# A change to a kernel

A Trainium2 kernel in Tile for eight cores. Each change is traced through the code before it is run; then its result is given, and at the end why.

## The inputs

From the reference program:

~~~python
kernel_name = 'mk_seq_preln_d1_jaxref_r8_9f2772'
_drawn_inputs = setup_float32
def setup_float32(seed: int=0):
    np.random.seed(seed)
    _w = jnp.asarray
    def _L0_attn_setup():
        import jax, jax.numpy as jnp
        import numpy as np
        NUM_HEADS = 1
        LN_EPS = 1e-05
        key = jax.random.key(0)
        ks = jax.random.split(key, 4)
        B, L, D = (8, 512, 128)
        x = jax.random.normal(ks[0], (B, L, D), dtype=jnp.float32)
        qkv_w = jax.random.normal(ks[1], (3 * D, D), dtype=jnp.float32) * np.float32(np.sqrt(1.0 / D))
        qkv_b = jnp.zeros((3 * D,), dtype=jnp.float32)
        proj_w = jax.random.normal(ks[2], (D, D), dtype=jnp.float32) * np.float32(np.sqrt(1.0 / D))
        proj_b = jnp.zeros((D,), dtype=jnp.float32)
        return {'x': x, 'norm_w': jnp.ones((D,), dtype=jnp.float32), 'norm_b': jnp.zeros((D,), dtype=jnp.float32), 'qkv_w': qkv_w, 'qkv_b': qkv_b, 'proj_w': proj_w, 'proj_b': proj_b}
    _L0_attn_in = _L0_attn_setup()
    def _L0_ffn_setup():
        import jax, jax.numpy as jnp
        import numpy as np
        E, D, F = (8, 128, 512)
        B, S = (4, 256)
        def _layernorm(x, g, b, eps=1e-05):
            mu = jnp.mean(x, axis=-1, keepdims=True)
            var = jnp.var(x, axis=-1, keepdims=True)
            return (x - mu) * jax.lax.rsqrt(var + eps) * g + b
        key = jax.random.key(0)
        ks = jax.random.split(key, 5)
        return {'input_features': jax.random.normal(ks[0], (B, S, D), jnp.float32), 'centroids': jax.random.normal(ks[1], (E, D), jnp.float32) * 0.1, 'ln_g': jnp.ones((E, D), jnp.float32), 'ln_b': jnp.zeros((E, D), jnp.float32), 'w1': jax.random.normal(ks[2], (E, F, D), jnp.float32) * (1.0 / np.sqrt(D).astype(np.float32)), 'b1': jnp.zeros((E, F), jnp.float32), 'w2': jax.random.normal(ks[3], (E, D, F), jnp.float32) * (1.0 / np.sqrt(F).astype(np.float32)), 'b2': jnp.zeros((E, D), jnp.float32)}
    _L0_ffn_in = _L0_ffn_setup()
    _d = {'L0_attn_x': _L0_attn_in['x'], 'L0_attn_norm_w': _L0_attn_in['norm_w'], 'L0_attn_norm_b': _L0_attn_in['norm_b'], 'L0_attn_qkv_w': _L0_attn_in['qkv_w'], 'L0_attn_qkv_b': _L0_attn_in['qkv_b'], 'L0_attn_proj_w': _L0_attn_in['proj_w'], 'L0_attn_proj_b': _L0_attn_in['proj_b'], 'L0_ffn_centroids': _L0_ffn_in['centroids'], 'L0_ffn_ln_g': _L0_ffn_in['ln_g'], 'L0_ffn_ln_b': _L0_ffn_in['ln_b'], 'L0_ffn_w1': _L0_ffn_in['w1'], 'L0_ffn_b1': _L0_ffn_in['b1'], 'L0_ffn_w2': _L0_ffn_in['w2'], 'L0_ffn_b2': _L0_ffn_in['b2']}
    _x0 = _d['L0_attn_x']
    _d['L0_attn_x'] = jax.random.normal(jax.random.fold_in(jax.random.key(0), 1), (16, 256, 128), dtype=_x0.dtype)
    del _x0
    return _d
def setup_float32(seed=0):
    import zlib
    import numpy as np
    out = dict(_drawn_inputs(seed))
    spreads = {'L0_attn_norm_w': (1.0, 0.2),
     'L0_attn_norm_b': (0.0, 0.1),
     'L0_attn_qkv_b': (0.0, 0.1),
     'L0_attn_proj_b': (0.0, 0.1),
     'L0_ffn_ln_g': (1.0, 0.2),
     'L0_ffn_ln_b': (0.0, 0.41),
     'L0_ffn_b1': (0.0, 0.422),
     'L0_ffn_b2': (0.0, 0.305)}
    factors = {}
    for name, (base, spread) in spreads.items():
        noise = np.random.default_rng([zlib.crc32(name.encode()), seed]).standard_normal(out[name].shape)
        drawn = base * np.exp(spread * noise) if base else spread * noise
        out[name] = jnp.asarray(drawn.astype(out[name].dtype))
    for name, factor in factors.items():
        out[name] = (out[name] * factor).astype(out[name].dtype)
    return out
def setup_inputs():
    return {k: jnp.asarray(v).astype(jnp.bfloat16) for k, v in setup_float32(0).items()}
~~~

## The kernel

This version passes the check below.

~~~python
import math
import concourse.bass as bass
from concourse import mybir
from concourse.libnrt import PhysicalAddress
from concourse.replica_groups import get_dma_mask_from_physical, logical_to_physical_core_id
FP32 = mybir.dt.float32
BF16 = mybir.dt.bfloat16
FP16 = mybir.dt.float16
I16 = mybir.dt.int16
I32 = mybir.dt.int32
ACTF = mybir.ActivationFunctionType
ALU = mybir.AluOpType
AX = mybir.AxisListType
EPS = 1e-5
CAP = 64
ALLAX = ("core_a", "core_b", "hbm")
def input_shard_spec():
    return {
        "L0_attn_x": (ALLAX, None, None),
        "L0_ffn_ln_g": (ALLAX, None),
        "L0_ffn_ln_b": (ALLAX, None),
        "L0_ffn_w1": (ALLAX, None, None),
        "L0_ffn_b1": (ALLAX, None),
        "L0_ffn_w2": (ALLAX, None, None),
    }
def bf16(v):
    m, e = math.frexp(v)
    return math.ldexp(round(m * 256), e - 8)
def kernel(tc, ins, outs):
    nc = tc.nc
    out = outs[0]
    groups = [list(range(8))]
    x = ins["L0_attn_x"]
    ET = mybir.EngineType
    with (
        tc.sbuf_pool(name="sb", bufs=1) as sb,
        tc.psum_pool(name="ps", bufs=7) as ps,
        tc.psum_pool(name="psd", bufs=1) as psd,
        tc.manual_schedule(engines={ET.PE, ET.Activation, ET.DVE, ET.Pool}),
    ):
        def T(shape, dt, name):
            return sb.tile(shape, dt, name=name)
        def PS(dt=FP32):
            n = 512 if dt == FP32 else 1024
            return ps.tile([128, n], dt, name="ps", tag="ps")
        mm = nc.tensor.matmul
        tr = nc.tensor.transpose
        V, A, G = nc.vector, nc.scalar, nc.gpsimd
        xb = T([128, 4, 128], BF16, "xb")
        nc.sync.dma_start(
            out=xb[:].rearrange("p (n j) d -> p n j d", j=2),
            in_=x[:, :, :].rearrange("n (p j) d -> p n j d", j=2),
        )
        A.preload_act_table_set("natural_log_exp_and_others")
        wqkv = T([128, 3, 128], BF16, "wqkv")
        A.dma_start(out=wqkv[:], in_=ins["L0_attn_qkv_w"][:, :].rearrange("(c p) d -> p c d", p=128))
        def zeros(eng, t):
            eng.memset(t.bitcast(FP32), 0.0)
        def col(name, src, eng):
            t = T([128, 1], BF16, name)
            eng.dma_start(out=t[:], in_=src.rearrange("(p o) -> p o", o=1))
            return t
        def row0(name, src, n, eng):
            t = T([128, n], BF16, name)
            zeros(V, t[:])
            eng.dma_start(out=t[0:1, :], in_=src)
            return t
        nwc = col("nwc", ins["L0_attn_norm_w"][:], nc.sync)
        w1s = T([128, 4, 128], BF16, "w1s")
        A.dma_start(out=w1s[:], in_=ins["L0_ffn_w1"][0, :, :].rearrange("(p c) d -> p c d", c=4))
        nbc = col("nbc", ins["L0_attn_norm_b"][:], nc.sync)
        bqp = row0("bqp", ins["L0_attn_qkv_b"][:].rearrange("(o f) -> o f", o=1), 384, nc.sync)
        b1p = row0("b1p", ins["L0_ffn_b1"][:, :], 512, nc.sync)
        c8 = T([128, 128], BF16, "c8")
        zeros(V, c8[:])
        nc.sync.dma_start(out=c8[0:8, :], in_=ins["L0_ffn_centroids"][:, :])
        wp = T([128, 128], BF16, "wp")
        nc.sync.dma_start(out=wp[:], in_=ins["L0_attn_proj_w"][:, :])
        pbc = col("pbc", ins["L0_attn_proj_b"][:], nc.sync)
        w2s = T([128, 512], BF16, "w2s")
        nc.sync.dma_start(out=w2s[:], in_=ins["L0_ffn_w2"][0, :, :])
        b2q = T([128, 4, 128], BF16, "b2q")
        zeros(V, b2q[:])
        for i in range(4):
            nc.sync.dma_start(out=b2q[8 * i:8 * i + 8, i, :], in_=ins["L0_ffn_b2"][:, :])
        pid = nc.sync.partition_id()
        b2p = T([128, 1024], BF16, "b2p")
        ohT = T([128, 128], BF16, "ohT")
        ohs = T([128, 128], BF16, "ohs")
        ident = T([128, 128], BF16, "ident")
        zeros(G, ident[:])
        G.affine_select(out=ident[:], in_=ident[:], compare_op=ALU.not_equal, fill=1.0, base=0,
                        pattern=[[-1, 128]], channel_multiplier=1)
        idm = T([128, 128], FP16, "idm")
        zeros(G, idm[:])
        G.affine_select(out=idm[:], in_=idm[:], compare_op=ALU.not_equal, fill=1.0, base=-1,
                        pattern=[[-1, 128]], channel_multiplier=1)
        G.memset(idm[0:1, 0:127], -1.0)
        gc = col("gc", ins["L0_ffn_ln_g"][0, :], nc.gpsimd)
        lbc = col("lbc", ins["L0_ffn_ln_b"][0, :], nc.gpsimd)
        ones = T([128, 128], BF16, "ones")
        V.memset(ones[:], 1.0)
        e0 = T([128, 128], BF16, "e0")
        zeros(V, e0[:])
        V.memset(e0[0:1, :], 1.0)
        e127 = T([128, 128], BF16, "e127")
        zeros(V, e127[:])
        V.memset(e127[0:1, 127:128], 1.0)
        z = T([128, 4, 130], FP16, "z")
        V.memset(z[:, :, 128:129], 1.0)
        z2 = T([128, 4, 130], BF16, "z2")
        EPS2 = EPS * EPS / (1.0 + EPS)
        eps1 = T([128, 1], FP32, "eps1")
        V.memset(eps1[:], EPS)
        eps2 = T([128, 1], FP32, "eps2")
        V.memset(eps2[:], EPS2)
        epc = T([128, 1], BF16, "epc")
        root = (128 * EPS2) ** 0.5
        hi = bf16(root)
        V.memset(epc[:], 0.0)
        V.memset(epc[0:1, :], hi)
        V.memset(epc[32:33, :], bf16(root - hi))
        ex = T([128, 4, 1], FP32, "ex")
        V.memset(ex[:], -0.5)
        exh = T([128, 4, 1], FP32, "exh")
        V.memset(exh[:], 0.5)
        bpt = T([128, 128], FP16, "bpt")
        zeros(V, bpt[:])
        icm = T([128, 137], FP16, "icm")
        V.memset(icm[:, 136:137], 1.0 / 128)
        id16 = T([128, 128], FP16, "id16")
        utri = T([128, 128], BF16, "utri")
        off = T([128, 32], BF16, "off")
        iop = T([128, 4], FP32, "iop")
        iot = T([128, 8 * CAP], I16, "iot")
        res = [T([128, 4, 256], BF16, f"res{k}") for k in range(4)]
        scr = psd.tile([128, 512], FP32, name="scr", tag="scr")
        def keep_busy(k):
            for _ in range(k):
                mm(scr[:, 0:128], ident[:], ident[:], start=True, stop=True)
        def power(out, in0, eps, exponent, name, eng=G):
            t = T(list(in0.shape), FP32, name)
            eng.tensor_scalar(out=t[:], in0=in0, scalar1=eps, scalar2=None, op0=ALU.add)
            G.tensor_tensor(out=out, in0=t[:], in1=exponent, op=ALU.pow)
        keep_busy(20)
        st = T([128, 4, 6], FP32, "st")
        mv = T([128, 4, 2], FP32, "mv")
        s12 = T([128, 4, 1], FP32, "s12")
        r12 = T([128, 4, 1], FP32, "r12")
        r1 = T([128, 4, 1], FP32, "r1")
        nwf = T([128, 2], FP32, "nwf")
        ba = T([128, 128], FP16, "ba")
        be = T([128, 128], BF16, "be")
        rho = T([128, 4, 1], FP32, "rho")
        def half(n):
            return slice(2 * n, 2 * n + 2)
        def norm(i):
            V.tensor_scalar(out=z[:, i, 0:128], in0=xb[:, i, :], scalar1=mv[:, i, 0:1],
                            scalar2=r12[:, i, :], op0=ALU.subtract, op1=ALU.mult)
        def stats(i):
            V.bn_stats(out=st[:, i, :], in_=xb[:, i, :])
        def aggr(i):
            V.bn_aggr(out=mv[:, i, :], in_=st[:, i, :])
        lv = T([128, 4, 1], FP32, "lv")
        lw = T([128, 4, 1], FP32, "lw")
        def root(out, in_, t, bias, exponent):
            A.activation(out=t, in_=in_, func=ACTF.Ln, bias=bias)
            A.activation(out=out, in_=t, func=ACTF.Exp, scale=exponent)
        def rstd(n):
            root(r12[:, half(n), :], mv[:, half(n), 1:2], lv[:, half(n), :], eps2[:], -0.5)
        stats(0)
        stats(1)
        aggr(0)
        aggr(1)
        rstd(0)
        stats(2)
        stats(3)
        aggr(2)
        aggr(3)
        G.tensor_copy(out=nwf[:, 0:1], in_=nwc[:])
        V.tensor_scalar(out=ba[:, 0:127], in0=idm[:, 0:127], scalar1=nwf[:, 0:1], scalar2=None, op0=ALU.mult)
        G.tensor_copy(out=ba[:, 127:128], in_=nbc[:])
        norm(0)
        norm(1)
        G.tensor_copy(out=nwf[:, 1:2], in_=gc[:])
        G.tensor_copy(out=be[:, 127:128], in_=lbc[:])
        G.tensor_scalar(out=be[:, 0:127], in0=idm[:, 0:127], scalar1=nwf[:, 1:2], scalar2=None, op0=ALU.mult)
        G.iota(iot[:], pattern=[[1, 8 * CAP]], base=0, channel_multiplier=0)
        pt = PS(BF16)
        for c in range(3):
            tr(pt[:, c * 128:(c + 1) * 128], wqkv[:, c, :], ident[:])
        wT = T([128, 384], FP16, "wT")
        A.copy(out=wT[:, 0:256], in_=pt[:, 0:256])
        rstd(1)
        A.copy(out=wT[:, 256:384], in_=pt[:, 256:384])
        V.tensor_copy(out=id16[:], in_=ident[:])
        norm(2)
        norm(3)
        V.tensor_scalar(out=icm[:, 0:128], in0=id16[:], scalar1=-1.0 / 128, scalar2=None, op0=ALU.add)
        keep_busy(3)
        w1T = T([128, 512], BF16, "w1T")
        pq = PS()
        mm(pq[:, 0:256], e127[:], bqp[:, 0:256], start=True, stop=False)
        mm(pq[:, 0:256], ba[:], wT[:, 0:256], start=False, stop=True)
        wqk = T([128, 256], FP16, "wqk")
        wv = T([128, 128], FP16, "wv")
        g = T([128, 2, 128], FP16, "g")
        t1 = T([128, 2, 128], FP16, "t1")
        nmx = T([128, 2], FP32, "nmx")
        pr = T([128, 2, 128], FP16, "pr")
        sm = T([128, 2], FP32, "sm")
        wsend = T([128, 2, 512], BF16, "wsend")
        dg = T([128, 4, 128], FP16, "dg")
        zT = T([128, 512], FP16, "zT")
        wpa = T([128, 138], FP16, "wpa")
        cb = T([128, 8], FP16, "cb")
        pg = [PS(), PS()]
        def gram(n):
            for j in range(2):
                zi = z[:, 2 * n + j, 1:129]
                mm(pg[n][:, 0:128], zi, zi, start=j == 0, stop=j == 1)
        def score(n):
            mm(pg[n][:, 256:384], wqk[:, 0:128], t1[:, n, :], start=True, stop=True)
        def neg_max(n):
            V.tensor_reduce(out=nmx[:, n:n + 1], in_=pg[n][:, 256:384], axis=AX.X, op=ALU.max, negate=True)
        def expo(n):
            A.activation(out=pr[:, n, :], in_=pg[n][:, 256:384], func=ACTF.Exp,
                         bias=nmx[:, n:n + 1], scale=1.0, accum_out=sm[:, n:n + 1])
        wall = [T([128, 8, 512], BF16, f"wall{k}") for k in range(2)]
        weights = tc.collective(replica_groups=groups, shared_outs=[w[:] for w in wall], sems=2)
        cw = weights.__enter__()
        incs = []
        def send_weights(k):
            incs.append(cw.remote_dma_broadcast_einops(wall[k][:], wsend[:, k, :], remote_sem=cw.sems[k],
                                                       repeat="R p f -> S p R f"))
        A.copy(out=wqk[:], in_=pq[:, 0:256])
        gram(0)
        pt1 = [PS(BF16), PS(BF16)]
        for c in range(4):
            tr(pt1[c // 2][:, c % 2 * 128:(c % 2 + 1) * 128], w1s[:, c, :], ident[:])
        A.activation(out=g[:, 0, :], in_=pg[0][:, 0:128], func=ACTF.Copy, scale=1.0 / 16)
        A.copy(out=w1T[:, 0:256], in_=pt1[0][:, 0:256])
        A.activation(out=lw[:], in_=mv[:, :, 1:2], func=ACTF.Ln, bias=eps1[:])
        pc = PS()
        mm(pc[:, 0:128], c8[:], ident[:], start=True, stop=True)
        ct = T([128, 8], FP16, "ct")
        pw1 = [PS(), PS()]
        for h in range(2):
            mm(pw1[h][:, 0:256], e127[:], b1p[:].rearrange("o (p c) -> o c p", c=4)[:, 2 * h:2 * h + 2, :],
               start=True, stop=False)
        mm(pg[0][:, 128:256], g[:, 0, :], wqk[:, 128:256], start=True, stop=True)
        gram(1)
        V.tensor_copy(out=ct[:], in_=pc[:, 0:8])
        V.tensor_copy(out=w1T[:, 256:512], in_=pt1[1][:, 0:256])
        A.copy(out=t1[:, 0, :], in_=pg[0][:, 128:256])
        A.activation(out=r1[:], in_=lw[:], func=ACTF.Exp, scale=-0.5)
        mm(pc[:, 128:136], icm[:, 0:128], ct[:], start=True, stop=True)
        V.reciprocal(out=s12[:], in_=r12[:])
        V.tensor_scalar(out=g[:, 1, :], in0=pg[1][:, 0:128], scalar1=1.0 / 16, scalar2=None, op0=ALU.mult)
        for h in range(2):
            mm(pw1[h][:, 0:256], be[:], w1T[:, h * 256:(h + 1) * 256], start=False, stop=True)
        score(0)
        mm(pg[1][:, 128:256], g[:, 1, :], wqk[:, 128:256], start=True, stop=True)
        for h in range(2):
            A.copy(out=wsend[:, 0, h * 256:(h + 1) * 256], in_=pw1[h][:, 0:256])
        V.scalar_tensor_tensor(out=rho[:], in0=r1[:], scalar=1.0, in1=s12[:], op0=ALU.add, op1=ALU.mult)
        V.tensor_copy(out=icm[:, 128:136], in_=pc[:, 128:136])
        neg_max(0)
        V.tensor_copy(out=t1[:, 1, :], in_=pg[1][:, 128:256])
        G.tensor_copy(out=bpt[:, 127:128], in_=pbc[:])
        send_weights(0)
        def diag(i, eng):
            eng.tensor_scalar(out=dg[:, i, :], in0=id16[:], scalar1=rho[:, i, :], scalar2=None, op0=ALU.mult)
        diag(0, G)
        diag(1, G)
        pzw = PS(FP16)
        pz, pt2 = pzw[:, 0:512], pzw[:, 512:1024].bitcast(BF16)
        for i in range(4):
            tr(pz[:, i * 128:(i + 1) * 128], z[:, i, 1:129], id16[:])
        pp = PS()
        mm(pp[:, 0:137], wp[:], icm[:, 0:137], start=True, stop=True)
        mm(pp[:, 144:152], idm[:], icm[:, 128:136], start=True, stop=True)
        score(1)
        mm(pq[:, 256:384], bqp[:, 256:384], e127[:], start=True, stop=False)
        mm(pq[:, 256:384], wT[:, 256:384], ba[:], start=False, stop=True)
        expo(0)
        V.tensor_copy(out=cb[:], in_=pp[:, 144:152])
        V.tensor_copy(out=wpa[:, 0:137], in_=pp[:, 0:137])
        neg_max(1)
        V.reciprocal(out=sm[:, 0:1], in_=sm[:, 0:1])
        A.copy(out=wv[:], in_=pq[:, 256:384])
        w2v = w2s[:].rearrange("d (p c) -> d c p", c=4)
        for c in range(4):
            tr(pt2[:, c * 128:(c + 1) * 128], w2v[:, c, :], ident[:])
        keep_busy(4)
        expo(1)
        wps = T([128, 2, 138], FP16, "wps")
        u = T([128, 2, 138], FP16, "u")
        m = T([128, 2, 138], FP16, "m")
        zc = T([128, 4, 8], FP32, "zc")
        pu = pg
        pm = [PS(), PS()]
        po = [PS(), PS()]
        pov = [p[:].rearrange("p (j f) -> p j f", j=2) for p in po]
        def own(n):
            for j in range(2):
                mm(pov[n][:, j, 128:129], ones[:], epc[:], start=j == 0, stop=False)
            for j in range(2):
                mm(pov[n][:, j, 0:128], dg[:, 2 * n + j, :], z[:, 2 * n + j, 0:128], start=False, stop=False)
        def attend(n):
            if n == 1:
                V.reciprocal(out=sm[:, n:n + 1], in_=sm[:, n:n + 1])
            V.tensor_scalar(out=wps[:, n, 0:137], in0=wpa[:, 0:137], scalar1=sm[:, n:n + 1], scalar2=None,
                            op0=ALU.mult)
            mm(pu[n][:, 0:137], pr[:, n, :], wps[:, n, 0:137], start=True, stop=True)
        def scores8(n, evac):
            for i in (2 * n, 2 * n + 1):
                mm(pp[:, 160 + 8 * i:168 + 8 * i], zT[:, i * 128:(i + 1) * 128], cb[:], start=True, stop=True)
            if evac:
                zc_evac(n)
        def zc_evac(n):
            V.tensor_tensor(out=zc[:, half(n), :],
                            in0=pp[:, 160 + 16 * n:176 + 16 * n].rearrange("p (i e) -> p i e", i=2),
                            in1=rho[:, half(n), :].to_broadcast([128, 2, 8]), op=ALU.mult)
        def mix(n):
            mm(pm[n][:, 0:137], wv[:], u[:, n, 0:137], start=False, stop=True)
        attend(0)
        for n in range(2):
            mm(pm[n][:, 0:137], bpt[:], icm[:, 0:137], start=True, stop=False)
        keep_busy(2)
        diag(2, V)
        A.copy(out=u[:, 0, 0:137], in_=pu[0][:, 0:137])
        A.copy(out=zT[:, 0:256], in_=pz[:, 0:256])
        A.copy(out=zT[:, 256:512], in_=pz[:, 256:512])
        own(0)
        mix(0)
        attend(1)
        diag(3, V)
        own(1)
        scores8(0, False)
        A.copy(out=u[:, 1, 0:137], in_=pu[1][:, 0:137])
        A.copy(out=wsend[:, 1, :], in_=pt2[:, 0:512])
        V.tensor_copy(out=m[:, 0, 0:137], in_=pm[0][:, 0:137])
        zc_evac(0)
        pa = [p[:, 256:384] for p in pm]
        pav = [p[:, 0:32].rearrange("p (j f) -> p j f", j=2) for p in pa]
        def affinity(n):
            for i in (2 * n, 2 * n + 1):
                mm(pav[n][:, i % 2, 0:9], zT[:, i * 128:(i + 1) * 128], m[:, n, 128:137], start=True, stop=True)
        def stream(n):
            for i in (2 * n, 2 * n + 1):
                mm(pov[n][:, i % 2, 0:128], zT[:, i * 128:(i + 1) * 128], m[:, n, 0:128], start=False, stop=i % 2 == 1)
        affinity(0)
        mix(1)
        A.copy(out=m[:, 1, 0:137], in_=pm[1][:, 0:137])
        stream(0)
        scores8(1, False)
        keep_busy(5)
        affinity(1)
        stream(1)
        G.affine_select(out=utri[:], in_=ones[:], compare_op=ALU.is_gt, fill=0.0, base=0,
                        pattern=[[1, 128]], channel_multiplier=-1)
        G.iota(off[:, 0:16].rearrange("p (j e) -> p j e", j=2), pattern=[[0, 2], [CAP, 8]], base=0,
               channel_multiplier=0, allow_small_or_imprecise_dtypes=True)
        G.iota(off[:, 16:32].rearrange("p (j k q) -> p j k q", j=2, q=2), pattern=[[0, 2], [2 * CAP, 4], [-CAP, 2]],
               base=CAP, channel_multiplier=0, allow_small_or_imprecise_dtypes=True)
        G.iota(iop[:], pattern=[[2 * CAP, 4]], base=0, channel_multiplier=1, allow_small_or_imprecise_dtypes=True)
        zeros(G, ohs[:])
        send_weights(1)
        aff = T([128, 4, 8], FP32, "aff")
        mx = T([128, 4, 1], FP32, "mx")
        oh = T([128, 4, 8], BF16, "oh")
        sl = T([128, 4, 8], FP32, "sl")
        slot = T([128, 4, 1], FP32, "slot")
        slh = T([128, 4, 1], FP16, "slh")
        P = T([128, 4, 8 * CAP], BF16, "P")
        v2 = T([128, 4, 1], FP32, "v2")
        junk = T([128, 4, 130], BF16, "junk")
        m2 = T([128, 4, 1], FP32, "m2")
        sbc = T([128, 512], FP16, "sbc")
        yf = T([128, 4, 128], FP32, "yf")
        def r_aff(n):
            V.tensor_tensor(out=aff[:, half(n), :], in0=pav[n][:, :, 0:8], in1=zc[:, half(n), :], op=ALU.add)
        def r_max(n):
            V.tensor_reduce(out=mx[:, half(n), :], in_=aff[:, half(n), :], axis=AX.X, op=ALU.max)
        def r_hot(n):
            V.tensor_tensor(out=oh[:, half(n), :], in0=aff[:, half(n), :],
                            in1=mx[:, half(n), :].to_broadcast([128, 2, 8]), op=ALU.is_equal)
            mm(pa[n][:, 64:80], e0[:], off[:, 16 * n:16 * n + 16], start=True, stop=False)
            mm(pa[n][:, 64:80], utri[:], oh[:, half(n), :].rearrange("p i e -> p (i e)"), start=False, stop=False)
            mm(pa[n][:, 72:80], ones[:], oh[:, 2 * n, :], start=False, stop=True)
        def r_mean(n):
            V.tensor_tensor(out=m2[:, half(n), :], in0=pav[n][:, :, 8:9], in1=mv[:, half(n), 0:1], op=ALU.add)
        def r_slot(n):
            for i in (2 * n, 2 * n + 1):
                V.scalar_tensor_tensor(out=sl[:, i, :], in0=pa[n][:, 64 + 8 * (i % 2):72 + 8 * (i % 2)], scalar=1.0,
                                       in1=oh[:, i, :], op0=ALU.mult, op1=ALU.mult, accum_out=slot[:, i, :])
        def perm(i):
            V.tensor_scalar(out=P[:, i, :], in0=iot[:], scalar1=slot[:, i, :], scalar2=None, op0=ALU.is_equal)
        def square(i):
            A.activation(out=junk[:, i, 0:129], in_=pov[i // 2][:, i % 2, 0:129], func=ACTF.Square,
                         scale=128 ** -0.5, accum_out=v2[:, i, :])
        def features(n):
            A.copy(out=z2[:, half(n), 0:128], in_=pov[n][:, :, 0:128])
        cm = T([128, 2], FP32, "cm")
        r_aff(0)
        r_mean(0)
        r_max(0)
        zc_evac(1)
        r_hot(0)
        r_aff(1)
        r_mean(1)
        r_max(1)
        r_slot(0)
        keep_busy(3)
        r_hot(1)
        keep_busy(3)
        perm(0)
        ohv = oh[:].rearrange("p (n j) e -> p n j e", j=2)
        pk = pa[0][:, 96:112].rearrange("p (n e) -> p n e", n=2)
        mm(pk, ones[:], ohv[:, :, 0, :], start=True, stop=False)
        mm(pk, ones[:], ohv[:, :, 1, :], start=False, stop=True)
        perm(1)
        r_slot(1)
        perm(2)
        V.tensor_copy(out=slh[:], in_=slot[:])
        perm(3)
        def logs(n):
            A.activation(out=lv[:, half(n), :], in_=v2[:, half(n), :], func=ACTF.Ln)
        def deviations(n):
            A.activation(out=z2[:, half(n), 128:129], in_=lv[:, half(n), :], func=ACTF.Exp, scale=0.5)
        square(0)
        square(1)
        features(0)
        logs(0)
        features(1)
        deviations(0)
        square(2)
        square(3)
        logs(1)
        deviations(1)
        r2 = T([128, 4, 1], FP32, "r2")
        al = T([128, 4, 1], FP32, "al")
        r2p = T([128, 4, 1], FP32, "r2p")
        vs = T([128, 4, 1], FP32, "vs")
        power(r2[:], v2[:], EPS - EPS2, ex[:], "vr2")
        G.tensor_tensor(out=al[:], in0=mx[:], in1=r2[:], op=ALU.mult)
        G.tensor_scalar(out=r2p[:], in0=r2[:], scalar1=1.0, scalar2=None, op0=ALU.add)
        zeros(G, b2p[:])
        nc.sync.dma_start(out=b2p[127:128, :], in_=ins["L0_ffn_b2"][:, :].rearrange("(o e) d -> o (e d)", o=1))
        for k in range(2):
            cw.wait_inc(cw.sems[k], incs[k], acquire=[wall[k][:]])
        weights.__exit__(None, None, None)
        zgs = T([128, 8, 128], BF16, "zgs")
        zgv = zgs[:].rearrange("p (k q) (h s) -> p k q h s", q=2, h=2)
        pgz = [PS(), PS(), PS()]
        pb = PS()
        gv = [p[:].rearrange("p (k q s) -> p k q s", k=4, q=2) for p in pgz]
        for i in range(2):
            mm(pgz[0][:], z2[:, i, 1:129], P[:, i, :], start=i == 0, stop=i == 1)
        keep_busy(3)
        for i in range(4):
            mm(pb[:, i * 128:(i + 1) * 128], slh[:, i, :].to_broadcast([128, 128]), id16[:], start=True, stop=True)
        for i in range(2, 4):
            for h in range(2):
                mm(pgz[1 + h][:, 0:256], z2[:, i, 1:129],
                   P[:, i, :].rearrange("p (k q s) -> p k q s", k=4, q=2)[:, :, 1 - h, :], start=i == 2, stop=i == 3)
        for q in range(2):
            A.copy(out=zgv[:, :, q, q, :], in_=gv[0][:, :, q, :])
        A.copy(out=yf[:, half(0), :], in_=pov[0][:, :, 0:128])
        V.tensor_tensor(out=ohs[:, 0:32].rearrange("p (i e) -> p i e", i=4), in0=oh[:],
                        in1=z2[:, :, 128:129].to_broadcast([128, 4, 8]), op=ALU.mult)
        flag = T([128, 1], I32, "flag")
        V.tensor_reduce(out=cm[:, 0:1], in_=pa[0][:, 96:112], axis=AX.X, op=ALU.max)
        V.tensor_reduce(out=cm[:, 1:2], in_=pa[0][:, 96:112], axis=AX.X, op=ALU.add)
        V.tensor_copy(out=sbc[:, 0:256], in_=pb[:, 0:256])
        V.scalar_tensor_tensor(out=flag[:], in0=cm[:, 1:2], scalar=CAP - 512.0, in1=cm[:, 0:1], op0=ALU.add,
                               op1=ALU.max)
        for k in (0, 2):
            V.tensor_copy(out=zgv[:, k:k + 2, 0, 1, :],
                          in_=pgz[1][:, k * 64:k * 64 + 128].rearrange("p (k s) -> p k s", k=2))
        A.copy(out=zgv[:, :, 1, 0, :], in_=pgz[2][:, 0:256].rearrange("p (k s) -> p k s", k=4))
        A.copy(out=yf[:, half(1), :], in_=pov[1][:, :, 0:128])
        V.tensor_copy(out=sbc[:, 256:512], in_=pb[:, 256:512])
        PT = T([128, 4, 512], BF16, "PT")
        def ptile(k):
            V.tensor_scalar(out=PT[:, k, :], in0=sbc[:], scalar1=iop[:, k:k + 1], scalar2=None, op0=ALU.is_equal)
        base = T([128, 4, 128], FP32, "base")
        hT = T([128, 8, 512], BF16, "hT")
        ys = T([128, 4, 2, 128], BF16, "ys")
        py = [None] * 8
        pf = [None] * 2
        ph1 = {}
        def up_part(e, n):
            if e not in ph1:
                ph1[e] = PS()
            h = (n + e) % 2
            for c in range(4):
                mm(ph1[e][:, c * 128 + h * CAP:c * 128 + (h + 1) * CAP], wall[0][:, e, c * 128:(c + 1) * 128],
                   zgs[:, e, h * CAP:(h + 1) * CAP], start=True, stop=True)
        def up(e):
            if e in ph1:
                ph = ph1[e]
                up_part(e, 1)
            else:
                ph = PS()
                for c in range(4):
                    mm(ph[:, c * 128:(c + 1) * 128], wall[0][:, e, c * 128:(c + 1) * 128], zgs[:, e, :],
                       start=True, stop=True)
            if e % 2 == 0:
                A.activation(out=hT[:, e, :], in_=ph[:], func=ACTF.Relu)
            else:
                V.tensor_scalar(out=hT[:, e, :], in0=ph[:], scalar1=0.0, scalar2=None, op0=ALU.max)
        def down(e):
            py[e] = PS()
            o = py[e][:, 0:128]
            for c in range(4):
                mm(o, hT[:, e, c * 128:(c + 1) * 128], wall[1][:, e, c * 128:(c + 1) * 128], start=c == 0, stop=c == 3)
        def yevac(k):
            lo, hi = slice(0, CAP), slice(CAP, 128)
            A.copy(out=ys[lo, k, 0, :], in_=py[2 * k][lo, 0:128])
            A.copy(out=ys[hi, k, 1, :], in_=py[2 * k][hi, 0:128])
            for n, rows in ((0, hi), (1, lo)):
                if k == 0:
                    V.tensor_copy(out=ys[rows, k, n, :], in_=py[2 * k + 1][rows, 0:128])
                else:
                    A.copy(out=ys[rows, k, n, :], in_=py[2 * k + 1][rows, 0:128])
        def scatter(k, n):
            for j in range(2):
                i = 2 * n + j
                mm(pf[n][:, j * 128:(j + 1) * 128], PT[:, k, i * 128:(i + 1) * 128], ys[:, k, n, :],
                   start=False, stop=(k == 3 and j == 1))
        lo, hi = slice(0, CAP), slice(CAP, 128)
        def gate():
            A.activation(out=al[:], in_=al[:], func=ACTF.Exp, scale=-1.0)
            G.tensor_scalar(out=al[:], in0=al[:], scalar1=1.0, scalar2=None, op0=ALU.add)
            G.tensor_tensor(out=vs[:], in0=al[:], in1=v2[:], op=ALU.mult)
            G.tensor_tensor(out=vs[:], in0=al[:], in1=vs[:], op=ALU.mult)
            G.tensor_tensor(out=al[:], in0=vs[:], in1=ex[:], op=ALU.pow)
        for e in (0, 2, 1):
            up_part(e, 0)
        many = nc.values_load(flag[0:1, 0:1], engines=(ET.PE, ET.Activation, ET.DVE))
        up(0)
        up(1)
        up(2)
        gate()
        for i in range(4):
            G.tensor_scalar(out=base[:, i, :], in0=yf[:, i, :], scalar1=r2p[:, i, :], scalar2=m2[:, i, :],
                            op0=ALU.mult, op1=ALU.add)
        up(3)
        ptile(0)
        up(4)
        down(0)
        ptb = py[0][:, 256:320].bitcast(BF16)
        tr(ptb, ohs[:], ident[:])
        down(1)
        yevac(0)
        A.copy(out=ohT[:], in_=ptb)
        ptile(1)
        up(5)
        down(2)
        up(6)
        down(3)
        pf[0], pf[1] = psd.tile([128, 512], FP32, name="pf0", tag="scr"), PS()
        for i in range(4):
            mm(pf[i // 2][:, i % 2 * 128:(i % 2 + 1) * 128], ohT[:], b2q[:, i, :], start=i % 2 == 0, stop=False)
        scatter(0, 0)
        yevac(1)
        ptile(2)
        up(7)
        down(4)
        scatter(0, 1)
        down(5)
        yevac(2)
        ptile(3)
        down(6)
        down(7)
        scatter(1, 0)
        scatter(1, 1)
        scatter(2, 0)
        V.tensor_copy(out=ys[lo, 3, 0, :], in_=py[6][lo, 0:128])
        V.tensor_copy(out=ys[hi, 3, 1, :], in_=py[6][hi, 0:128])
        A.copy(out=ys[hi, 3, 0, :], in_=py[7][hi, 0:128])
        A.copy(out=ys[lo, 3, 1, :], in_=py[7][lo, 0:128])
        scatter(3, 0)
        scatter(2, 1)
        scatter(3, 1)
        z2T = T([128, 512], BF16, "z2T")
        hd = T([128, 4, 512], BF16, "hd")
        wgt = T([128, 8], FP32, "wgt")
        ohd = T([128, 4, 8], FP32, "ohd")
        with tc.If(many > CAP):
            V.tensor_scalar(out=wgt[:], in0=off[:, 0:8], scalar1=-1.0, scalar2=8.0 * CAP, op0=ALU.mult, op1=ALU.add)
            for i in range(4):
                V.tensor_tensor(out=ohd[:, i, :], in0=oh[:, i, :], in1=wgt[:], op=ALU.mult)
            V.tensor_reduce(out=mx[:], in_=ohd[:], axis=AX.X, op=ALU.max)
            V.tensor_tensor(out=ohd[:], in0=ohd[:], in1=mx[:].to_broadcast([128, 4, 8]), op=ALU.is_equal)
            V.tensor_tensor(out=ohd[:], in0=ohd[:], in1=al[:].to_broadcast([128, 4, 8]), op=ALU.mult)
            V.memset(al[:], 0.0)
            pT = PS(BF16)
            for i in range(4):
                tr(pT[:, i * 128:(i + 1) * 128], z2[:, i, 1:129], ident[:])
            A.copy(out=z2T[:], in_=pT[:, 0:512])
            ph = [PS(), PS()]
            pd = PS()
            for e in range(8):
                for c in range(4):
                    mm(ph[c % 2][:], wall[0][:, e, c * 128:(c + 1) * 128], z2T[:], start=True, stop=True)
                    A.activation(out=hd[:, c, :], in_=ph[c % 2][:], func=ACTF.Relu)
                for i in range(4):
                    tok = slice(i * 128, (i + 1) * 128)
                    mm(pd[:, tok], z2T[:, tok], b2p[:, e * 128:(e + 1) * 128], start=True, stop=False)
                    for c in range(4):
                        mm(pd[:, tok], hd[:, c, tok], wall[1][:, e, c * 128:(c + 1) * 128], start=False, stop=c == 3)
                for i in range(4):
                    V.scalar_tensor_tensor(out=base[:, i, :], in0=pd[:, i * 128:(i + 1) * 128],
                                           scalar=ohd[:, i, e:e + 1], in1=base[:, i, :], op0=ALU.mult, op1=ALU.add)
        fin = [T([128, 2, 128], BF16, f"fin{n}") for n in range(2)]
        for i in range(4):
            V.scalar_tensor_tensor(out=fin[i // 2][:, i % 2, :], in0=pf[i // 2][:, i % 2 * 128:(i % 2 + 1) * 128],
                                   scalar=al[:, i, :], in1=base[:, i, :], op0=ALU.mult, op1=ALU.add)
        ov = out[:, :, :].rearrange("(r n) (p j) d -> p r n (j d)", r=8, j=2)
        src = [fin[n][:].rearrange("p i d -> p (i d)") for n in range(2)]
        with tc.collective(replica_groups=groups, shared_outs=[r[:] for r in res], sems=4) as cc2:
            send_to_rank0(tc, cc2, res, src)
        with tc.If(pid == 0):
            for n in range(2):
                nc.sync.dma_start(out=ov[:, 0, n, :], in_=src[n])
            for n in range(2):
                nc.sync.dma_start(out=ov[:, 1:4, n, :], in_=res[2 * n][:, 1:4, :])
                nc.sync.dma_start(out=ov[:, 4:8, n, :], in_=res[2 * n + 1][:])
def send_to_rank0(tc, cc, res, src):
    for arm in tc.SwitchCoreId([mybir.EngineType.Pool], n=128):
        rank = arm.logical % 8
        first = arm.logical - rank
        node = getattr(arm, "node_id_4", 0)
        p0 = logical_to_physical_core_id(first, node)
        if rank == 0:
            total = [0, 0]
            for r in range(1, 8):
                pr = logical_to_physical_core_id(first + r, node)
                total[r // 4] += bin(get_dma_mask_from_physical(pr, p0)).count("1")
            cc.wait_entry_barrier(synchronizes=[r[:] for r in res])
            for k in range(4):
                cc.wait_inc(cc.sems[k], total[k % 2], acquire=[res[k][:]])
        else:
            mask = get_dma_mask_from_physical(arm.pa.phys, p0)
            pa = PhysicalAddress.from_phys(p0)
            for n in range(2):
                k = 2 * n + rank // 4
                cc.remote_dma(res[k][:, rank % 4, :], src[n], remote_sem=cc.sems[k], pid=pa.pnc, routing_id=pa.rid,
                              dma_engine_mask=mask)
~~~

## The check

Each version is built for the chip and then run in the instruction-level simulator with its race detector on. The run must end, and the outputs must be finite and agree with the reference within bounds. A version can fail by a data race, a semaphore race, a deadlock, NaN or inf, wrong values, a read of memory that it has not written, or a refusal by the build. The simulator fills memory that was never written with NaN and refuses most reads of bytes that still belong to an earlier tile. Tile gives a tile its slot at its first write; tiles of one tag take their slots in the order in which the code first writes them, while other ready work may be reordered; a deadlock over slots is found when the kernel is built. The race detector takes semaphore waits and drains, with what follows from them, as order. Queue order serves between TensorE's matmuls and transposes, except in the row-tile case below; on another engine it does not order a compute instruction's write after an earlier compute instruction's read, whatever the distance. It also counts as data races, when nothing orders them, two engines on one PSUM bank and 32-partition quadrant, reads included; two matmuls from different row tiles of one tiling mode into one bank and quadrant; and two Pool instructions in which different Q7 cores both read or both write the same 16 partitions, the cores being counted from each operand's start partition. A wait on an engine's compute instruction covers its earlier compute instructions. Most reads of SBUF or PSUM bytes last written under another tensor's name are refused, padding included.

## Change 1, to the kernel above

~~~diff
--- before.py
+++ after.py
@@ -414,6 +414,7 @@
         r_slot(0)
         keep_busy(3)
         r_hot(1)
+        G.tensor_copy(out=slh[:, half(0), :], in_=slot[:, half(0), :])
         keep_busy(3)
         perm(0)
         ohv = oh[:].rearrange("p (n j) e -> p n j e", j=2)
@@ -422,8 +423,8 @@
         mm(pk, ones[:], ohv[:, :, 1, :], start=False, stop=True)
         perm(1)
         r_slot(1)
+        G.tensor_copy(out=slh[:, half(1), :], in_=slot[:, half(1), :])
         perm(2)
-        V.tensor_copy(out=slh[:], in_=slot[:])
         perm(3)
         def logs(n):
             A.activation(out=lv[:, half(n), :], in_=v2[:, half(n), :], func=ACTF.Ln)
@@ -454,11 +455,11 @@
         zgs = T([128, 8, 128], BF16, "zgs")
         zgv = zgs[:].rearrange("p (k q) (h s) -> p k q h s", q=2, h=2)
         pgz = [PS(), PS(), PS()]
-        pb = PS()
         gv = [p[:].rearrange("p (k q s) -> p k q s", k=4, q=2) for p in pgz]
         for i in range(2):
             mm(pgz[0][:], z2[:, i, 1:129], P[:, i, :], start=i == 0, stop=i == 1)
         keep_busy(3)
+        pb = PS()
         for i in range(4):
             mm(pb[:, i * 128:(i + 1) * 128], slh[:, i, :].to_broadcast([128, 128]), id16[:], start=True, stop=True)
         for i in range(2, 4):
@@ -468,12 +469,10 @@
         for q in range(2):
             A.copy(out=zgv[:, :, q, q, :], in_=gv[0][:, :, q, :])
         A.copy(out=yf[:, half(0), :], in_=pov[0][:, :, 0:128])
-        V.tensor_tensor(out=ohs[:, 0:32].rearrange("p (i e) -> p i e", i=4), in0=oh[:],
-                        in1=z2[:, :, 128:129].to_broadcast([128, 4, 8]), op=ALU.mult)
+        V.tensor_copy(out=sbc[:, 0:256], in_=pb[:, 0:256])
         flag = T([128, 1], I32, "flag")
         V.tensor_reduce(out=cm[:, 0:1], in_=pa[0][:, 96:112], axis=AX.X, op=ALU.max)
         V.tensor_reduce(out=cm[:, 1:2], in_=pa[0][:, 96:112], axis=AX.X, op=ALU.add)
-        V.tensor_copy(out=sbc[:, 0:256], in_=pb[:, 0:256])
         V.scalar_tensor_tensor(out=flag[:], in0=cm[:, 1:2], scalar=CAP - 512.0, in1=cm[:, 0:1], op0=ALU.add,
                                op1=ALU.max)
         for k in (0, 2):
@@ -482,6 +481,8 @@
         A.copy(out=zgv[:, :, 1, 0, :], in_=pgz[2][:, 0:256].rearrange("p (k s) -> p k s", k=4))
         A.copy(out=yf[:, half(1), :], in_=pov[1][:, :, 0:128])
         V.tensor_copy(out=sbc[:, 256:512], in_=pb[:, 256:512])
+        V.tensor_tensor(out=ohs[:, 0:32].rearrange("p (i e) -> p i e", i=4), in0=oh[:],
+                        in1=z2[:, :, 128:129].to_broadcast([128, 4, 8]), op=ALU.mult)
         PT = T([128, 4, 512], BF16, "PT")
         def ptile(k):
             V.tensor_scalar(out=PT[:, k, :], in0=sbc[:], scalar1=iop[:, k:k + 1], scalar2=None, op0=ALU.is_equal)
@@ -489,6 +490,7 @@
         hT = T([128, 8, 512], BF16, "hT")
         ys = T([128, 4, 2, 128], BF16, "ys")
         py = [None] * 8
+        pairs, banks = [None] * 3, [None] * 4
         pf = [None] * 2
         ph1 = {}
         def up_part(e, n):
@@ -512,19 +514,19 @@
             else:
                 V.tensor_scalar(out=hT[:, e, :], in0=ph[:], scalar1=0.0, scalar2=None, op0=ALU.max)
         def down(e):
-            py[e] = PS()
-            o = py[e][:, 0:128]
+            if e % 2 == 0 or e == 7:
+                bank = PS()
+                py[e], py[e ^ 1] = bank[:, 0:128], bank[:, 128:256]
+                banks[e // 2] = bank
+                if e < 6:
+                    pairs[e // 2] = bank[:, 0:256].rearrange("p (n d) -> p n d", n=2)
+            o = py[e]
             for c in range(4):
                 mm(o, hT[:, e, c * 128:(c + 1) * 128], wall[1][:, e, c * 128:(c + 1) * 128], start=c == 0, stop=c == 3)
         def yevac(k):
             lo, hi = slice(0, CAP), slice(CAP, 128)
-            A.copy(out=ys[lo, k, 0, :], in_=py[2 * k][lo, 0:128])
-            A.copy(out=ys[hi, k, 1, :], in_=py[2 * k][hi, 0:128])
-            for n, rows in ((0, hi), (1, lo)):
-                if k == 0:
-                    V.tensor_copy(out=ys[rows, k, n, :], in_=py[2 * k + 1][rows, 0:128])
-                else:
-                    A.copy(out=ys[rows, k, n, :], in_=py[2 * k + 1][rows, 0:128])
+            A.copy(out=ys[lo, k, :, :], in_=pairs[k][lo, :, :])
+            A.copy(out=ys[hi, k, :, :], in_=pairs[k][hi, ::-1, :])
         def scatter(k, n):
             for j in range(2):
                 i = 2 * n + j
@@ -551,9 +553,9 @@
         ptile(0)
         up(4)
         down(0)
-        ptb = py[0][:, 256:320].bitcast(BF16)
+        down(1)
+        ptb = banks[0][:, 256:320].bitcast(BF16)
         tr(ptb, ohs[:], ident[:])
-        down(1)
         yevac(0)
         A.copy(out=ohT[:], in_=ptb)
         ptile(1)
~~~

### Trace

1. Hunks in order.
 - (a) Pool `G.tensor_copy` of `slh[:, half(0), :]` after `r_hot(1)`.
 - (b) The second half after `r_slot(1)`; the single V copy of `slh` goes.
 - (c) `pb = PS()` moves below `keep_busy(3)`.
 - (d) The `sbc[:, 0:256]` copy moves ahead of the `cm` reduces, and the `ohs` product leaves that place.
 - (e) The `ohs` product returns after the second `sbc` copy.
 - (f) New lists `pairs` and `banks`.
 - (g) `down` takes one `ps` bank per pair of experts, and a new one for e = 7. `yevac` makes two ScalarE copies over three-dimensional views, one with `::-1`.
 - (h) `down(1)` moves ahead of the transpose `ptb`, which now sits in `banks[0]`.

2. Hunks (a) and (b): are the operands legal and ordered? `slot` is an SBUF fp32 tile and `slh` an SBUF fp16 tile, so Pool touches no PSUM. `r_slot(0)` writes `slot[:, 0:2]` through `accum_out` on V before the first copy is issued; `r_slot(1)` writes `slot[:, 2:4]` before the second. Both are V-to-Pool dependencies on tiles, for which semaphores are generated. The readers `slh[:, i, :].to_broadcast([128, 128])` run on PE after both. The two Pool copies start at partition 0 and cover all 128, so each Q7 core stays on its own 16 partitions. The later Pool work (`power`, needing `v2`) waits on ScalarE, which does not wait on these copies. No cycle shows here.

3. Hunk (c): a tile gets its slot at its first write. The first `ps` writes remain pgz[0], pb, pgz[1], pgz[2], so the order is unchanged.

4. Hunk (d): can V now wait on `pb` while `pb` waits on V? The `cm` reduces read `pa[0]`, which lies in pm[0], and they now come behind the copy that needs `pb`. The question is whether `pb` needs the slot of pm[0]. At that point the banks with readers still to come are pm[0] (`cm`), po[0] and po[1] (`yf`): three. pg[0] and pg[1] were last read for `u`, pzw for `zT` and `wsend`, pp by `zc_evac(1)`, pm[1] by `r_slot(1)`, all earlier on their queues. Seven slots less three leaves four, and pgz[0], pb, pgz[1], pgz[2] are four. So pm[0] need not be released for `pb`. The slack is zero but sufficient.

5. Hunk (e): `ohs[:, 0:32]` is written on V after `zeros(G, ohs[:])` and read by `tr(ptb, ohs[:], ident[:])` much later on PE. Nothing between on V depends on that transpose. `z2[:, :, 128:129]` was written by `deviations`. This closes.

6. Hunk (h): `ptb` is `banks[0][:, 256:320]` viewed as BF16: 64 fp32 columns, 128 bf16 elements, starting at byte 1024. `py[0]` holds columns 0 to 127, `py[1]` 128 to 255. No overlap. Does the transpose or `down(1)` disturb `down(0)`? On the PSUM page of the Trainium skill, starting a group clears the written bits of the whole bank on the quadrants touched, not the data. `down(0)` has finished its four matmuls when `down(1)` starts, and both have finished when `tr` starts. The sums survive.

7. Hunk (g), `yevac` for k = 0. `pairs[0]` is [128, 2, 128], index 0 for expert 0, index 1 for expert 1. Low rows: `ys[lo,0,0]` gets py[0], `ys[lo,0,1]` gets py[1], as in the removed lines. High rows with `::-1`: `ys[hi,0,0]` gets py[1], `ys[hi,0,1]` gets py[0], again as removed. The reversed middle step is -128 elements within one partition, so dim 0 still gives the partitions; the SBUF page reports a backwards step measured for VectorE. For ScalarE on PSUM, and for the slicing in the builder, the Trainium skill does not say. That leaves a small doubt about a refusal.

8. Hunk (g), `down`, run by hand.
 - e = 0: condition true, bank B0; py[0] = B0[0:128], py[1] = B0[128:256]; pairs[0] set.
 - e = 1: condition false; writes py[1], in B0.
 - e = 2, 3 and 4, 5 repeat this with B1 and B2.
 - e = 6: condition true, bank B3; py[6] = B3[0:128], py[7] = B3[128:256]; banks[3] = B3. The four matmuls write B3[0:128].
 - e = 7: `e == 7` makes the condition true, bank B4. The line `py[e], py[e ^ 1] = bank[:, 0:128], bank[:, 128:256]` uses 7 ^ 1 = 6. So py[7] = B4[0:128] and py[6] = B4[128:256]. The matmuls write B4[0:128] only.

9. Does anyone read py[6] before the reassignment? `yevac` is called with 0, 1 and 2 only. The reads of expert 6 come after both calls `down(6)` and `down(7)`: `V.tensor_copy(out=ys[lo, 3, 0, :], in_=py[6][lo, 0:128])` and the one for `hi`. Python evaluates `py[6]` there, so it names B4[128:256]. Expert 6's sums in B3[0:128] have no reader.

10. Who writes B4[128:256]? `o = py[e]` for e = 7 is B4[0:128], with `o` the only output of the loop. `ptb` lies in `banks[0]`. `scatter` writes `pf`. No line writes those columns under that tile's name. The slot came from the `ps` tag, whose earlier tiles filled it (an up-projection bank `ph` writes all 512 columns), so the bytes still belong to an earlier tile; a fresh one would hold NaN. Either way the read is refused before `scatter(3, 0)` can use the values.

11. Slots in the rest of the tail: B0 to B4 are five banks against eight before, so pressure falls. B3 has no reader and can be released after its matmuls. B4 is first written by `down(7)`, so it has a slot when V reads it. The neighbours `py[7][hi, 0:128]` and `[lo, ...]` read B4[0:128], which is written. V and ScalarE both read B4 in the same quadrants; the bank-level tracking of Tile serializes two engines on one bank.

12. Weighing: the read of B4[128:256] through the rebound `py[6]` occurs on every schedule and lies outside the `tc.If`, on every core. Ahead of it stands only the possible builder refusal of `::-1`, which no printed line supports. The zero-slack slots of step 4 close by count. The forecast is a refused read of bytes that the tile never wrote, at the first V copy into `ys[lo, 3, 0, :]`.

Verdict before the run: it reads memory that it has not written, or goes out of bounds (chance of passing: 3 in 100).

### Result

The version read memory that it had not written, or went out of bounds.

~~~text
concourse.bass_interp.WorkerFailure: Worker process crashed during simulation: 2 (exit code 1), 3 (exit code 1), 4 (exit code 1), 5 (exit code 1), 6 (exit code 1), 7 (exit code 1)
Worker 2 raised RuntimeError: Attempt to read data for psum tensor ps_645 (id: 35) accessed memory that's potentially conflicting with
- ps_588 (line 45, id: 27)
(The other workers' errors are in this exception's `raised`, and on stderr.)
~~~

## Trying a fix

Steps 8 to 10 found it: `py[e ^ 1]` at e = 7 rebinds `py[6]`. The refused tensor ps_645 is likely the bank of `down(7)`, and ps_588 an earlier tile of that slot. The repair binds the partner only for e < 6, keeping two banks for experts 6 and 7.

~~~diff
--- before.py
+++ after.py
@@ -517,7 +517,8 @@
             if e % 2 == 0 or e == 7:
                 bank = PS()
-                py[e], py[e ^ 1] = bank[:, 0:128], bank[:, 128:256]
+                py[e] = bank[:, 0:128]
                 banks[e // 2] = bank
                 if e < 6:
+                    py[e + 1] = bank[:, 128:256]
                     pairs[e // 2] = bank[:, 0:256].rearrange("p (n d) -> p n d", n=2)
             o = py[e]
~~~

`py[6]` now stays in the bank that `down(6)` writes, and `py[7]` names columns 0 to 127 of its own bank. The new load is that the bank of expert 6 stays live until the V copies. With `pf[1]` and the bank of expert 7 that makes three of seven slots, and no later tile precedes those copies. The reversed view in `yevac` passed the build; a race or wrong value hidden behind the refusal is the remaining risk. Chance of passing: 90 in 100.

The patched version passed the check.

The run confirms that `py[6]` now names the bank that `down(6)` fills, and that the reversed view and the slots hold in the simulator; the patched version was not run on a chip. The patch cures the fault, adds no order and gives up nothing of the change, since experts 6 and 7 keep separate banks. No hunk was tested alone. Tying the message's tensors to particular banks stays a likely reading.

## Why change 1 failed

The rule is the check's: most reads of bytes still held by an earlier tile, made under another tensor's name, are refused. Before the change each `down(e)` took its own bank by `py[e] = PS()`, so no call could rebind another expert's entry.

A chip would be harmed (not run): by the code, expert 6's sums are never read, and stale PSUM words go into `ys` and through `scatter(3, 0)` and `scatter(3, 1)` into the output.

The trace in hindsight. Step 8 decided it by running `down` for e = 6 and 7; steps 9 and 10 carried it to the read. Step 10 expected bytes of an earlier tile, and the message reports that. Step 7's doubt over `::-1` on ScalarE is settled for the builder and the simulator by the patched version, which keeps it; a chip is not run. The zero-slack slots of step 4 also stand in that version, and it passed.

To carry over. When several tiles are merged into shared banks through a table of views, run the allocating function for every index, the exceptional last ones above all, and check that no later call rebinds an entry whose data is still to be read.
